# Two-layer masked graph attention over 4096 nodes with residual connections

A Trainium2 kernel in raw Bass, and a series of changes to it. Each change is traced through the code, then its result is given.

Each layer walks eight chunks of 512 query nodes, and each chunk takes 32 steps of 128 key nodes. In a layer 0 step TensorE writes scores into one of two PSUM buffers, ScalarE takes their Exp into one of two `probs` slots, GpSimd and VectorE add up the softmax denominators of the two heads, and TensorE accumulates the weighted values in `weighted`. During chunk c, TensorE and VectorE also prepare chunk c + 1: VectorE converts the adjacency to a mask, TensorE forms rough scores, and VectorE reduces them to row maxima that TensorE and ScalarE move into `q_low`. Layer 1 runs a similar pipeline with rings of four buffers and a leaky-ReLU score. The engines run their own instruction streams, and counting semaphores raised by `then_inc` and awaited by `wait_ge` order them.

## The inputs

The reference program's inputs, by name, type and shape:

~~~text
x: float32 [4096, 128]
adj: int32 [4096, 4096]
L0_gnn_Wq: float32 [128, 128]
L0_gnn_Wk: float32 [128, 128]
L0_gnn_Wv: float32 [128, 128]
L0_gnn_weightr: float32 [128, 128]
L0_gnn_weightd: float32 [128, 128]
L0_gnn_bias: float32 [128]
L1_gnn_weight: float32 [128, 128]
L1_gnn_weight_a1: float32 [128, 1]
L1_gnn_weight_a2: float32 [128, 1]
~~~

## The kernel

This version passes the check below. Parts that the changes do not touch are left out, as marked.

~~~python
from contextlib import ExitStack
import concourse.bass as bass
from concourse import mybir
from concourse.alu_op_type import AluOpType as ALU
F32 = mybir.dt.float32
F32R = mybir.dt.float32r
BF16 = mybir.dt.bfloat16
I32 = mybir.dt.int32
ACT = mybir.ActivationFunctionType
AX = mybir.AxisListType
P = 128
N = 4096
D = 128
HEADS = 2
DH = D // HEADS
CH = 512
NCH = N // CH
NT = N // P
TPC = CH // P
GROUPS = N // CH
UNITS = TPC * GROUPS
STAGES = 4
EPS = 1e-5
MASKED = -float(2 ** 53)
SCALE = float(DH) ** -0.5
SLOPE0 = 0.01
SLOPE1 = 0.2
LOWEST = -3.0e38
FIRST_UNIT, LAST_UNIT = 4, 28
FIRST_TOP, LAST_TOP = 3, 25
AHEAD = 3
def spread(count, first, last, m):
    return [v for v in range(count) if first + v * (last - first + 1) // count == m]
def halves_at(m):
    return spread(HEADS * UNITS, FIRST_UNIT, LAST_UNIT, m)
def tops_at(m):
    return spread(UNITS, FIRST_TOP, LAST_TOP, m)
def need(engine, semaphore, value):
    if not isinstance(value, int) or value > 0:
        engine.wait_ge(semaphore, value)
def over_chunks(body):
    def run(engine):
        body(0, 0)
        with engine.Fori(0, (NCH - 2) // 2) as i:
            body(i * 2 + 1, 1)
            body(i * 2 + 2, 0)
        body(NCH - 1, (NCH - 1) % 2)
    return run
def build(nc, x, adj, wq, wk, wv, wo, bias, w1, a12, out):
    q_dram = nc.dram_tensor("q_scaled", (D, N), F32, kind="Internal").ap()
    f1_dram = nc.dram_tensor("f1", (NT, P), F32, kind="Internal").ap()
    x1_dram = nc.dram_tensor("x1", (P, NT, D), F32, kind="Internal").ap()
    mask_dram = nc.dram_tensor("mask", (NCH, P, TPC, N), BF16, kind="Internal").ap()
    with ExitStack() as keep:
        def sb(name, shape, dt, ctx=keep):
            return ctx.enter_context(nc.sbuf_tensor(name, shape, dt))
# ... lines 57 to 69 left out
        shared["nodes_ready"] = keep.enter_context(nc.semaphore("nodes_ready"))
# ... lines 71 to 74 left out
def aggregate(nc, T, tiles):
    for t in tiles:
        last = nc.vector.bn_aggr(T["moments"][:, t, :], T["stats"][:, t, :])
    return last
# ... lines 79 to 89 left out
def chained(dve, semaphore):
    count = [0]
    def chain(instruction):
        count[0] += 1
        instruction.then_inc(semaphore, 1)
        dve.wait_ge(semaphore, count[0])
    return chain
def layer0(nc, ctx, T, x, adj, wq, wk, wv, wo, bias, q_dram, mask_dram, x1_dram):
    def sb(name, shape, dt):
        return ctx.enter_context(nc.sbuf_tensor(name, shape, dt))
    def sem(name):
        return ctx.enter_context(nc.semaphore("l0_" + name))
# ... lines 102 to 131 left out
    scores = [ctx.enter_context(nc.psum_tensor(f"scores{b}", [P, HEADS, CH], F32)) for b in range(2)]
    rough = ctx.enter_context(nc.psum_tensor("rough", [P, HEADS, CH], F32))
    weighted = ctx.enter_context(nc.psum_tensor("weighted", [P, CH], F32))
    misc = ctx.enter_context(nc.psum_tensor("misc", [P, CH], F32))
# ... lines 136 to 161 left out
    NORM_PARTS = [range(2 * TPC), range(2 * TPC, NT)]
    LAG = 2
    PER_GROUP = TPC * HEADS
    NEPI = 5
    with nc.Block() as block:
        @block.sync
        def _(sp):
# ... lines 169 to 171 left out
            sp.dma_start(bias_all[:], bias.partition_broadcast(P)).then_inc(b_loaded, 16)
            def load_adjacency(c, units=range(UNITS)):
                for u in units:
                    g, j = u // TPC, u % TPC
                    if not (isinstance(c, int) and c == 0):
                        sp.wait_ge(mask_done, c * UNITS + (u - STAGES + 1))
                    elif j < TPC - 1:
                        need(sp, pool_converted, (g - 1) * (TPC - 1) + (j + 1))
                    else:
                        need(sp, dve_converted, g)
                    rows = adj_t[bass.ds(c * TPC + j, 1), :, g * CH:(g + 1) * CH]
                    sp.dma_start(staged[:, u % STAGES, :],
                                 rows.rearrange("o p m -> (o p) m")).then_inc(adj_loaded[u % STAGES], 16)
            def load_q(c):
                need(sp, q_low_done, c * HEADS)
                for h in range(HEADS):
                    for twice in range(2):
                        sp.dma_start(q_raw[twice * DH:(twice + 1) * DH, h, :],
                                     q_dram[h * DH:(h + 1) * DH, bass.ts(c, CH)]).then_inc(q_raw_loaded, 16)
            load_adjacency(0, range(2 * STAGES))
            sp.wait_ge(q_stored, 16)
            load_q(0)
            load_adjacency(0, range(2 * STAGES, UNITS))
            sp.wait_ge(q_stored, 16 * NCH)
            def chunk(c, par):
                sp.wait_ge(mask_done, (c + 1) * UNITS)
                sp.dma_start(mask_dram[bass.ds(c, 1)].rearrange("o p t m -> (o p) t m"),
                             mask[:, par]).then_inc(mask_stored, 16)
                if not isinstance(c, int) or c + 1 < NCH:
                    load_q(c + 1)
                    load_adjacency(c + 1)
                elif c == NCH - 1:
                    sp.wait_ge(scores_done, c * NT)
                    sp.wait_ge(x1_stored, (NCH - 2) * 16)
                    before = (NCH - 2) * CH
                    sp.dma_start(nodes1[:, 0:before], x1_dram.rearrange("p t d -> p (t d)")[:, 0:before]
                                 ).then_inc(T["nodes_ready"], 16)
                if not isinstance(c, int) or c > 0:
                    store_x1(c - 1)
                load_x(c)
            def store_x1(e):
# ... lines 213 to 215 left out
                if isinstance(e, int) and e >= NCH - 2:
                    sp.dma_start(nodes1[:, e * CH:(e + 1) * CH], y[:]).then_inc(T["nodes_ready"], 16)
            def load_x(e):
                need(sp, x1_stored, e * 16)
# ... lines 220 to 228 left out
        def _(pool):
# ... lines 230 to 241 left out
            for g in range(GROUPS):
                for j in range(TPC - 1):
                    pool.wait_ge(adj_loaded[j], (g + 1) * 16)
                    need(pool, pool_converted, g * (TPC - 1) + j)
                    nc.gpsimd.tensor_scalar(mask[:, 0, j, g * CH:(g + 1) * CH], staged[:, j, :],
                                            0.0, MASKED, ALU.is_le, ALU.mult).then_inc(pool_converted, 1)
            pool.wait_ge(pool_converted, GROUPS * (TPC - 1))
            def chunk(c, par):
                for m in range(NT):
                    pool.wait_ge(exp_done, c * NT + (m + 1))
                    if m == 0:
                        need(pool, den_done, c)
                        nc.gpsimd.tensor_tensor(sums[:, 0, :], probs[:, 0, 0, :],
                                                ones[:, 0:1].broadcast_to([P, CH]), ALU.mult).then_inc(sum_done[0], 1)
                    else:
                        pool.wait_ge(sum_done[0], c * NT + m)
                        nc.gpsimd.tensor_tensor(sums[:, 0, :], sums[:, 0, :], probs[:, m % 2, 0, :],
                                                ALU.add).then_inc(sum_done[0], 1)
            over_chunks(chunk)(pool)
        @block.scalar
        def _(act):
            def round_q(c, par):
                act.wait_ge(q_raw_loaded, (c + 1) * 64)
                for h in range(HEADS):
                    nc.scalar.activation(q_high[h][:, par, :], q_raw[:, h, :],
                                         ACT.Copy).then_inc(q_high_done, 1)
            for h in range(HEADS):
                for twice in range(2):
                    act.dma_start(w_k[:, h, twice * DH:(twice + 1) * DH],
                                  wk[:, h * DH:(h + 1) * DH]).then_inc(w_loaded, 16)
            act.dma_start(w_q[:], wq).then_inc(w_loaded, 16)
            act.dma_start(w_v[:], wv).then_inc(w_loaded, 16)
            def root(part):
                tiles = NORM_PARTS[part]
                some = slice(tiles[0], tiles[-1] + 1)
                act.wait_ge(var_ready, part + 1)
                nc.scalar.activation(T["std"][:, some], T["newton"][:, some], ACT.Sqrt).then_inc(sqrt_done, 1)
            def relu_turned(k):
                act.wait_ge(turned, k + 1)
                need(act, projected, 4 * (k - 1))
                nc.scalar.activation(ht[:, k % 2, :], ps_t[:], ACT.Relu).then_inc(ht_ready, 1)
            root(0)
            relu_turned(0)
            for k in range(NCH):
                cols = slice(k * CH, (k + 1) * CH)
                for h in range(HEADS):
                    act.wait_ge(projected, 4 * k + h + 1)
                    nc.scalar.activation(k_split[h][:, cols], ps_k[h], ACT.Copy).then_inc(k_high_done, 1)
                    nc.scalar.activation(k_one[h][0:DH, cols], ps_k[h][0:DH, :],
                                         ACT.Copy).then_inc(k_one_done, 1)
                if k == 0:
                    root(1)
                act.wait_ge(projected, 4 * k + 3)
                need(act, q_stored, 16 * k)
                nc.scalar.activation(y[:], ps_q, ACT.Copy, scale=SCALE).then_inc(q_done, 1)
                act.wait_ge(q_done, k + 1)
                act.dma_start(q_dram[:, cols], y[:]).then_inc(q_stored, 16)
                if k + 1 < NCH:
                    relu_turned(k + 1)
                act.wait_ge(projected, 4 * k + 4)
                nc.scalar.activation(values[:, k * TPC:(k + 1) * TPC, :].rearrange("p t d -> p (t d)"),
                                     ps_v, ACT.Copy).then_inc(v_done, 1)
                if k == 1:
                    round_q(0, 0)
            def max_rows(c, par):
                act.wait_ge(max_turned, c + 1)
                for h in range(HEADS):
                    nc.scalar.activation(q_low[h][DH:DH + 1, par, :], rough[DH:DH + 1, h, :],
                                         ACT.Copy).then_inc(max_row, 1)
            max_rows(0, 0)
            def chunk(c, par):
                first = isinstance(c, int) and c == 0
                more = not isinstance(c, int) or c + 1 < NCH
                for m in range(NT):
                    s = c * NT + m
                    act.wait_ge(scores_done, s + 1)
                    need(act, pv_done, s - 1)
                    need(act, sum_done[0], s - 1)
                    need(act, sum_done[1], s - 1)
                    nc.scalar.activation(probs[:, m % 2], scores[m % 2][:], ACT.Exp).then_inc(exp_done, 1)
                    if m == 0 and not first:
                        act.wait_ge(pv_done, c * NT)
                        nc.scalar.activation(attended[:], weighted[:], ACT.Copy).then_inc(attended_done, 1)
                    if more and m == 1:
                        round_q(c + 1, 1 - par)
                    if more and m == NT - 2:
                        max_rows(c + 1, 1 - par)
            over_chunks(chunk)(act)
            act.wait_ge(pv_done, NCH * NT)
            nc.scalar.activation(attended[:], weighted[:], ACT.Copy).then_inc(attended_done, 1)
        @block.vector
        def _(dve):
            chain = chained(dve, norm_chain)
            nc.vector.memset(ones[:], 1.0).then_inc(consts, 1)
            nc.vector.memset(neg_max[:].bitcast(F32), 0.0).then_inc(consts, 1)
            def norm(part):
                tiles = NORM_PARTS[part]
# ... lines 339 to 347 left out
            def centre(k):
                need(dve, turned, k - 1)
                for j in range(TPC):
                    t = k * TPC + j
                    last = nc.vector.tensor_scalar(centred[:, k % 2, j * P:(j + 1) * P], nodes[:, t, :],
                                                   T["moments"][:, t, 0:1], T["rstd"][:, t:t + 1],
                                                   ALU.subtract, ALU.mult)
                last.then_inc(centred_ready, 1)
            def convert(c, par, u):
                if u == UNITS:
                    nc.vector.memset(pause[:], 0.0)
                    return
                g, j = u // TPC, u % TPC
                dve.wait_ge(adj_loaded[u % STAGES], (c * GROUPS + (g + 1)) * 16)
                nc.vector.tensor_scalar(mask[:, par, j, g * CH:(g + 1) * CH], staged[:, u % STAGES, :],
                                        0.0, MASKED, ALU.is_le, ALU.mult).then_inc(mask_done, 1)
            def top_of(c, par, u):
                g, j = u // TPC, u % TPC
                dve.wait_ge(mask_done, c * UNITS + (u + 1))
                dve.wait_ge(rough_done, (c * UNITS + (u + 1)) * HEADS)
                convert(c, par, u + 1)
                for h in range(HEADS):
                    bank = rough_banks[(HEADS * u + h) % 3]
                    nc.vector.tensor_tensor_reduce(
                        out=bank, in0=bank, in1=mask[:, par, j, g * CH:(g + 1) * CH],
                        scale=1.0, scalar=LOWEST, op0=ALU.add, op1=ALU.max,
                        accum_out=row_max[:, h, j, g:g + 1]).then_inc(rough_read, 1)
            def maxima(c):
                dve.wait_ge(rough_read, (c + 1) * UNITS * HEADS)
                nc.vector.tensor_reduce(top[:], row_max[:].rearrange("p h j g -> p (h j) g"), AX.X,
                                        ALU.max).then_inc(max_done, 1)
                dve.wait_ge(max_done, c * 2 + 1)
                nc.vector.tensor_scalar(neg_max[:, :, DH], top[:], -1.0, None,
                                        ALU.mult).then_inc(max_done, 1)
            def lower_q(c, par):
                for h in range(HEADS):
# ... lines 384 to 387 left out
            def convert_first(g):
                j = TPC - 1
                dve.wait_ge(adj_loaded[j], (g + 1) * 16)
                nc.vector.tensor_scalar(mask[:, 0, j, g * CH:(g + 1) * CH], staged[:, j, :],
                                        0.0, MASKED, ALU.is_le, ALU.mult).then_inc(dve_converted, 1)
            def top_first(v):
                u, h = v // HEADS, v % HEADS
# ... lines 395 to 397 left out
                else:
                    dve.wait_ge(dve_converted, g + 1)
                dve.wait_ge(rough_done, v + 1)
                bank = rough_banks[v % 3]
                nc.vector.tensor_tensor_reduce(
# ... lines 403 to 409 left out
            for k in range(NCH + LAG):
# ... lines 411 to 413 left out
                for h in range(HEADS):
                    if k < NCH:
                        cols = slice(k * CH, (k + 1) * CH)
                        dve.wait_ge(k_high_done, HEADS * k + h + 1)
                        nc.vector.tensor_tensor(k_split[h][DH:P, cols], ps_k[h][DH:P, :],
                                                k_split[h][DH:P, cols].bitcast(F32),
                                                ALU.subtract).then_inc(k_done, 1)
                    for v in halves[2 + 2 * h:4 + 2 * h]:
                        top_first(v)
# ... lines 423 to 428 left out
                if k == 1:
                    lower_q(0, 0)
            dve.wait_ge(pool_converted, GROUPS * (TPC - 1))
            dve.wait_ge(dve_converted, GROUPS)
            nc.vector.memset(pause[:], 0.0).then_inc(mask_done, UNITS)
            dve.wait_ge(consts, 2)
            maxima(0)
            nc.vector.memset(y_act[:], 0.0).then_inc(epilogue, NEPI)
            def sum_head1(c, m):
                dve.wait_ge(exp_done, c * NT + (m + 1))
                if m == 0:
                    need(dve, den_done, c)
                    nc.vector.tensor_copy(sums[:, 1, :], probs[:, 0, 1, :]).then_inc(sum_done[1], 1)
                else:
                    dve.wait_ge(sum_done[1], c * NT + m)
                    nc.vector.tensor_tensor(sums[:, 1, :], sums[:, 1, :], probs[:, m % 2, 1, :],
                                            ALU.add).then_inc(sum_done[1], 1)
            def finish(e):
                before = (e + 1) * NEPI
                dve.wait_ge(den_done, e + 1)
                nc.vector.reciprocal(rden[:], misc[:, 0:HEADS * TPC]).then_inc(epilogue, 1)
                dve.wait_ge(x_rows_loaded, (e + 1) * 32)
                dve.wait_ge(out_done, e + 1)
                dve.wait_ge(epilogue, before + 1)
                for h in range(HEADS):
                    for j in range(TPC):
                        cols = slice(j * P, (j + 1) * P)
                        last = nc.vector.scalar_tensor_tensor(
                            y[:, cols], rough[:, h, cols], rden[:, h * TPC + j:h * TPC + j + 1],
                            y[:, cols] if h else bias_all[:], ALU.mult, ALU.add)
                    last.then_inc(epilogue, 1)
                    dve.wait_ge(epilogue, before + (2 + h))
                nc.vector.scalar_tensor_tensor(y_act[:], y[:], SLOPE0, y[:], ALU.mult,
                                               ALU.max).then_inc(epilogue, 1)
                dve.wait_ge(epilogue, before + 4)
                nc.vector.tensor_tensor(y[:], x_rows[:], y_act[:], ALU.add).then_inc(epilogue, 1)
                dve.wait_ge(epilogue, before + NEPI)
                for j in range(TPC):
                    last = nc.vector.bn_stats(row_stats[:, j, :], y[:, j * P:(j + 1) * P])
                last.then_inc(stats1_done, 1)
                dve.wait_ge(stats1_done, 2 * e + 1)
                nc.vector.tensor_scalar(T["stats"][:, bass.ds(e * TPC, TPC), :], row_stats[:], 1.0, None,
                                        ALU.mult).then_inc(stats1_done, 1)
            def chunk(c, par):
                first = isinstance(c, int) and c == 0
                more = not isinstance(c, int) or c + 1 < NCH
                for m in range(NT):
                    if m > 0:
                        sum_head1(c, m - 1)
                    if m == 2 and not first:
                        finish(c - 1)
                    if m == 3 and more:
                        need(dve, scores_done, c * NT)
                        lower_q(c + 1, 1 - par)
                    if more:
                        if m == FIRST_UNIT:
                            need(dve, mask_stored, c * 16)
                            convert(c + 1, 1 - par, 0)
                        for v in halves_at(m):
                            if v % HEADS == HEADS - 1:
                                top_of(c + 1, 1 - par, v // HEADS)
                        if m == LAST_UNIT + 1:
                            maxima(c + 1)
                    elif m == 8:
                        dve.wait_ge(stats1_done, 2 * (NCH - 1))
                        aggregate(nc, T, range(NT - TPC))
                sum_head1(c, NT - 1)
            over_chunks(chunk)(dve)
            finish(NCH - 1)
        @block.tensor
        def _(pe):
            pe.wait_ge(ident_made, 6)
            pe.wait_ge(consts, 2)
            pe.wait_ge(w_loaded, 16 * 6)
            pe.wait_ge(b_loaded, 16)
            def turn(k):
                pe.wait_ge(centred_ready, k + 1)
                need(pe, ht_ready, k)
                for j in range(TPC):
                    cols = slice(j * P, (j + 1) * P)
                    last = nc.tensor.transpose(ps_t[:, cols], centred[:, k % 2, cols], ident[:])
                last.then_inc(turned, 1)
            def rough_scores(c, par, v):
                u, h = v // HEADS, v % HEADS
                g, j = u // TPC, u % TPC
                if v >= 3:
                    pe.wait_ge(rough_read, c * UNITS * HEADS + (v - 2))
                nc.tensor.matmul(rough_banks[v % 3], q_high[h][:, par, j * P:(j + 1) * P],
                                 k_split[h][:, g * CH:(g + 1) * CH], start=True,
                                 stop=True).then_inc(rough_done, 1)
            def turn_maxima(c):
                pe.wait_ge(max_done, (c + 1) * 2)
                for h in range(HEADS):
                    for j in range(TPC):
                        last = nc.tensor.matmul(rough[0:DH + 1, h, j * P:(j + 1) * P],
                                                neg_max[:, h * TPC + j, :], ident_r[:], start=True,
                                                stop=True)
                last.then_inc(max_turned, 1)
            turn(0)
            for k in range(NCH + LAG):
                halves = list(range(max(k - LAG, 0) * PER_GROUP, max(k - LAG + 1, 0) * PER_GROUP))
                if k == LAG:
                    pe.wait_ge(q_high_done, HEADS)
                if k == NCH:
                    pe.wait_ge(k_done, HEADS * NCH)
                for v in halves[:2]:
                    rough_scores(0, 0, v)
                if k < NCH:
                    pe.wait_ge(ht_ready, k + 1)
                for h in range(HEADS):
                    if k < NCH:
                        need(pe, k_done, HEADS * (k - 1) + h + 1)
                        need(pe, k_one_done, HEADS * (k - 1) + h + 1)
                        nc.tensor.matmul(ps_k[h], w_k[:, h, :], ht[:, k % 2, :], start=True,
                                         stop=True).then_inc(projected, 1)
                    for v in halves[2 + h:3 + h]:
                        rough_scores(0, 0, v)
                if k + 1 < NCH:
                    turn(k + 1)
                for v in halves[4:5]:
                    rough_scores(0, 0, v)
                if k < NCH:
                    need(pe, q_done, k)
                    nc.tensor.matmul(ps_q, w_q[:], ht[:, k % 2, :], start=True, stop=True).then_inc(projected, 1)
                for v in halves[5:6]:
                    rough_scores(0, 0, v)
                if k < NCH:
                    need(pe, v_done, k)
                    for j in range(TPC):
                        cols = slice(j * P, (j + 1) * P)
                        last = nc.tensor.matmul(ps_v[:, cols], ht[:, k % 2, cols], w_v[:], start=True, stop=True)
                    last.then_inc(projected, 1)
                for v in halves[6:]:
                    rough_scores(0, 0, v)
            pe.wait_ge(k_one_done, HEADS * NCH)
            pe.wait_ge(v_done, NCH)
            turn_maxima(0)
            def score(c, par, m):
                s = c * NT + m
                keys = slice(m * P, (m + 1) * P)
                bank = scores[m % 2]
                if m == 0:
# ... lines 571 to 575 left out
                if m == 0:
                    pe.wait_ge(mask_done, (c + 1) * UNITS)
                for j in range(TPC):
                    for h in range(HEADS):
# ... lines 580 to 588 left out
            def weigh(c, m):
                pe.wait_ge(exp_done, c * NT + (m + 1))
                for h in range(HEADS):
                    last = nc.tensor.matmul(weighted[h * DH:(h + 1) * DH, :],
                                            values[:, m, h * DH:(h + 1) * DH], probs[:, m % 2, h, :],
                                            start=(m == 0), stop=(m == NT - 1))
                last.then_inc(pv_done, 1)
            def denominators(e):
# ... lines 597 to 604 left out
                last.then_inc(den_done, 1)
            def project(e):
                pe.wait_ge(x_rows_loaded, (e + 1) * 32)
                for h in range(HEADS):
                    dims = slice(h * DH, (h + 1) * DH)
                    for j in range(TPC):
                        cols = slice(j * P, (j + 1) * P)
                        last = nc.tensor.matmul(rough[:, h, cols], attended[dims, cols],
                                                w_now[dims, :], start=True, stop=True)
                last.then_inc(out_done, 1)
            def chunk(c, par):
                first = isinstance(c, int) and c == 0
                more = not isinstance(c, int) or c + 1 < NCH
                for m in range(NT):
                    score(c, par, m)
                    if more:
                        if m == FIRST_UNIT:
                            pe.wait_ge(q_high_done, (c + 2) * HEADS)
                            if not first:
                                pe.wait_ge(epilogue, (c + 1) * NEPI)
                        if m == NT - 2:
                            turn_maxima(c + 1)
                        for v in halves_at(m)[:1]:
                            rough_scores(c + 1, 1 - par, v)
                    if m == 0 and not first:
                        weigh(c - 1, NT - 1)
                    if m == 1 and not first:
                        denominators(c - 1)
                        pe.wait_ge(attended_done, c)
                        project(c - 1)
                    if m > 0:
                        weigh(c, m - 1)
                    if more:
                        for v in halves_at(m)[1:]:
                            rough_scores(c + 1, 1 - par, v)
            over_chunks(chunk)(pe)
            weigh(NCH - 1, NT - 1)
            denominators(NCH - 1)
            pe.wait_ge(attended_done, NCH)
            project(NCH - 1)
def layer1(nc, ctx, T, w1, a12, mask_dram, x1_dram, f1_dram, out):
    def sb(name, shape, dt):
        return ctx.enter_context(nc.sbuf_tensor(name, shape, dt))
    def sem(name):
        return ctx.enter_context(nc.semaphore("l1_" + name))
# ... lines 650 to 656 left out
    RING = 4
# ... lines 658 to 682 left out
    scores = [ctx.enter_context(nc.psum_tensor(f"e{b}", [P, CH], F32)) for b in range(RING)]
    weighted = ctx.enter_context(nc.psum_tensor("weighted1", [P, CH], F32))
    misc = ctx.enter_context(nc.psum_tensor("misc1", [P, CH], F32))
    rows = ctx.enter_context(nc.psum_tensor("rows", [P, CH], F32))
    ps_f = ctx.enter_context(nc.psum_tensor("ps_f", [P, CH], F32))
# ... lines 688 to 705 left out
    def mask_loads(c, par):
        return (c + (2 - par)) // 2 * 16
    NSH = 7
    NEPI = 2
    out_t = out.rearrange("(t p) d -> p t d", p=P)
    with nc.Block() as block:
# ... lines 712 to 737 left out
            def chunk(c, par):
                first = isinstance(c, int) and c == 0
                more = not isinstance(c, int) or c + 1 < NCH
                if more:
                    if first:
                        sp.wait_ge(centred_ready, NCH)
                    load_mask(c + 1, 1 - par)
                    load_f1(c + 1, 1 - par)
                if not first:
                    store(c - 1)
                load_x1(c)
# ... lines 749 to 752 left out
        def _(pool):
            def chunk(c, par):
                for m in range(NT):
                    pool.wait_ge(exp_done, c * NT + (m + 1))
                    if m == 0:
                        need(pool, den_done, c)
                        nc.gpsimd.tensor_tensor(sums[:], probs[:, 0, :],
                                                ones[:, 0:1].broadcast_to([P, CH]), ALU.mult).then_inc(sum_done, 1)
                    else:
                        pool.wait_ge(sum_done, c * NT + m)
                        nc.gpsimd.tensor_tensor(sums[:], sums[:], probs[:, m % RING, :],
                                                ALU.add).then_inc(sum_done, 1)
            over_chunks(chunk)(pool)
        @block.scalar
        def _(act):
            act.wait_ge(var_ready, 1)
            nc.scalar.activation(T["std"][:], T["newton"][:], ACT.Sqrt).then_inc(sqrt_done, 1)
            for k in range(NCH):
                cols = slice(k * CH, (k + 1) * CH)
                act.wait_ge(turned, k + 1)
                need(act, projected, 3 * (k - 1))
                nc.scalar.activation(ht[:, k % 2, :], ps_t[k % 2][:], ACT.Relu).then_inc(ht_ready, 1)
                act.wait_ge(projected, 3 * k + 3)
                nc.scalar.activation(f2_all[:, cols], ps_f2[:], ACT.Copy).then_inc(all_done, 1)
            def copy_shift(c, par):
                act.wait_ge(shift_turned, c + 1)
                nc.scalar.activation(shift_row[0:2, par, :], rows[0:2, :], ACT.Copy).then_inc(shift_copied, 1)
            act.wait_ge(consts, 2)
            copy_shift(0, 0)
            act.wait_ge(f_scaled, 2)
            def relu_of(c, par, m):
                if m == 0:
                    act.wait_ge(f1_loaded[par], mask_loads(c, par))
                need(act, arg_done, c * NT + (m - RING + 1))
                nc.scalar.activation(relu[:, m % RING, :], f1_now[:, par, :], ACT.Relu,
                                     bias=f2_relu[:, m:m + 1], scale=1.0 - SLOPE1).then_inc(relu_done, 1)
# ... lines 789 to 791 left out
                need(act, pv_done, s - RING + 1)
                need(act, sum_done, s - RING + 1)
                nc.scalar.activation(probs[:, m % RING, :], arg[:, m % RING, :], ACT.Exp,
                                     bias=f2_exp[:, m:m + 1]).then_inc(exp_done, 1)
            for m in range(AHEAD):
                relu_of(0, 0, m)
            def chunk(c, par):
                first = isinstance(c, int) and c == 0
                more = not isinstance(c, int) or c + 1 < NCH
                for m in range(NT):
                    if m + AHEAD < NT:
                        relu_of(c, par, m + AHEAD)
                    elif more:
                        relu_of(c + 1, 1 - par, m + AHEAD - NT)
                    if more and m == LAST_TOP + 2:
                        copy_shift(c + 1, 1 - par)
                    exp_of(c, m)
                    if m == 0 and not first:
                        act.wait_ge(pv_done, c * NT)
                        nc.scalar.activation(attended[:], weighted[:], ACT.Copy).then_inc(attended_done, 1)
            over_chunks(chunk)(act)
            act.wait_ge(pv_done, NCH * NT)
            nc.scalar.activation(attended[:], weighted[:], ACT.Copy).then_inc(attended_done, 1)
        @block.vector
        def _(dve):
            chain = chained(dve, norm_chain)
            nc.vector.memset(ones_r[:].bitcast(F32), 1.0).then_inc(consts, 1)
            nc.vector.memset(shift_row[:].bitcast(F32), 0.0).then_inc(consts, 1)
            aggregate(nc, T, range(NT - TPC, NT)).then_inc(stats_done, 1)
            dve.wait_ge(stats_done, 1)
            norm_factors(nc, dve, T, range(NT), 0, chain, sqrt_done, var_ready)
            dve.wait_ge(w_turned, 1)
            nc.vector.tensor_copy(w_ht[:], rows[:, 0:P]).then_inc(w_copied, 1)
            dve.wait_ge(w_turned, 2)
            nc.vector.tensor_copy(w_f[:], ps_f[:, 0:2]).then_inc(w_copied, 1)
            dve.wait_ge(w_copied, 2)
            nc.vector.tensor_scalar(w_f2all[:], ones[:], w_f[:, 1:2], None, ALU.mult).then_inc(w_folded, 1)
            def centre(k):
                need(dve, turned, k - 1)
                for j in range(TPC):
                    t = k * TPC + j
                    last = nc.vector.tensor_scalar(centred[:, k % 2, j * P:(j + 1) * P], nodes[:, t, :],
                                                   T["moments"][:, t, 0:1], T["rstd"][:, t:t + 1],
                                                   ALU.subtract, ALU.mult)
                last.then_inc(centred_ready, 1)
            def top_waits(c, par, units, first):
                for u in units:
                    if u % GROUPS == 0:
                        dve.wait_ge(mask_loaded[par][u // GROUPS], mask_loads(c, par))
                if units:
                    need(dve, top_done, c * UNITS + (first + len(units) - 4))
            def top_of(c, par, u, slot):
                j, g = u // GROUPS, u % GROUPS
                nc.vector.tensor_tensor_reduce(
                    out=junk[:, slot % 4, :], in0=f2_all[:, g * CH:(g + 1) * CH],
                    in1=mask[:, 1 - par, j, g * CH:(g + 1) * CH],
                    scale=1.0, scalar=LOWEST, op0=ALU.add, op1=ALU.max,
                    accum_out=row_max[:, j, g:g + 1]).then_inc(top_done, 1)
            dve.wait_ge(T["nodes_ready"], 48)
            centre(0)
            centre(1)
            for k in range(NCH):
                tiles = slice(k * TPC, (k + 1) * TPC)
                dve.wait_ge(projected, 3 * k + 1)
                nc.vector.tensor_copy(values[:, tiles, :].rearrange("p t d -> p (t d)"),
                                      ps_h[:]).then_inc(h_done, 1)
                dve.wait_ge(projected, 3 * k + 2)
                nc.vector.tensor_copy(f_col[:, tiles, :].rearrange("p t f -> p (t f)"),
                                      ps_f[:, 0:2 * TPC]).then_inc(f_done, 1)
                if k + 2 < NCH:
                    centre(k + 2)
# ... lines 863 to 868 left out
            dve.wait_ge(f1_turned, 1)
            nc.vector.tensor_copy(f1_rows[:], rows[0:NT, 0:P]).then_inc(f1_ready, 1)
            dve.wait_ge(all_done, NCH)
            for j in range(TPC):
                u = j * GROUPS + GROUPS - 1
                top_waits(0, 0, [u], (GROUPS - 1) * TPC + j)
                top_of(0, 0, u, (GROUPS - 1) * TPC + j)
            dve.wait_ge(f_done, NCH)
            nc.vector.tensor_scalar(f2_relu[:], f_col[:, :, 1], 1.0 - SLOPE1, None, ALU.mult).then_inc(f_scaled, 1)
            nc.vector.tensor_scalar(f2_exp[:], f_col[:, :, 1], SLOPE1, None, ALU.mult).then_inc(f_scaled, 1)
            def shift_of(c):
                steps = [0]
# ... lines 881 to 884 left out
                f1 = f_col[:, bass.ds(c * TPC, TPC), 0]
                dve.wait_ge(top_done, (c + 1) * UNITS)
                step(nc.vector.tensor_reduce(tops[:, 0, :], row_max[:], AX.X, ALU.max))
                step(nc.vector.tensor_tensor(tops[:, 1, :], tops[:, 0, :], f1, ALU.add))
# ... lines 889 to 898 left out
            def finish(e):
                dve.wait_ge(den_done, e + 1)
                nc.vector.reciprocal(rden[:], misc[:, 0:TPC]).then_inc(epilogue, 1)
                dve.wait_ge(out_turned, e + 1)
                dve.wait_ge(x1_loaded, (e + 1) * 16)
                dve.wait_ge(epilogue, (e + 1) * NEPI + 1)
                for j in range(TPC):
                    cols = slice(j * P, (j + 1) * P)
                    last = nc.vector.scalar_tensor_tensor(result[:, cols], rows[:, cols], rden[:, j:j + 1],
                                                          x1_rows[:, cols],
                                                          ALU.mult, ALU.add)
                last.then_inc(epilogue, 1)
            def chunk(c, par):
                first = isinstance(c, int) and c == 0
                more = not isinstance(c, int) or c + 1 < NCH
                for m in range(NT):
                    if m == 6 and not first:
                        finish(c - 1)
                    tops = tops_at(m) if more else []
                    dve.wait_ge(relu_done, c * NT + (m + 1))
                    dve.wait_ge(scores_done, c * NT + (m + 1))
                    top_waits(c + 1, 1 - par, tops, tops[0] if tops else 0)
                    need(dve, exp_done, c * NT + (m - RING + 1))
                    nc.vector.tensor_tensor(arg[:, m % RING, :], scores[m % RING][:], relu[:, m % RING, :],
                                            ALU.add).then_inc(arg_done, 1)
                    for u in tops:
                        top_of(c + 1, 1 - par, u, u)
                    if more and m == LAST_TOP + 1:
                        shift_of(c + 1)
# ... lines 928 to 930 left out
        def _(pe):
            pe.wait_ge(w_loaded, 32)
            nc.tensor.transpose(rows[:, 0:P], w_h[:], ident[:]).then_inc(w_turned, 1)
            pe.wait_ge(w_copied, 1)
            nc.tensor.matmul(ps_f[:, 0:2], w_ht[:], a_col[:], start=True, stop=True).then_inc(w_turned, 1)
            pe.wait_ge(w_folded, 1)
            def turn(k):
                pe.wait_ge(centred_ready, k + 1)
                need(pe, ht_ready, k - 1)
                for j in range(TPC):
                    cols = slice(j * P, (j + 1) * P)
                    last = nc.tensor.transpose(ps_t[k % 2][:, cols], centred[:, k % 2, cols], ident[:])
                last.then_inc(turned, 1)
            turn(0)
            for k in range(NCH):
                if k + 1 < NCH:
                    turn(k + 1)
                pe.wait_ge(ht_ready, k + 1)
                need(pe, h_done, k)
                for j in range(TPC):
                    cols = slice(j * P, (j + 1) * P)
                    last = nc.tensor.matmul(ps_h[:, cols], ht[:, k % 2, cols], w_h[:], start=True, stop=True)
                last.then_inc(projected, 1)
                need(pe, f_done, k)
                for j in range(TPC):
                    last = nc.tensor.matmul(ps_f[:, 2 * j:2 * j + 2], ht[:, k % 2, j * P:(j + 1) * P], w_f[:],
                                            start=True, stop=True)
                last.then_inc(projected, 1)
                need(pe, all_done, k)
                nc.tensor.matmul(ps_f2[:], w_f2all[:], ht[:, k % 2, :], start=True,
                                 stop=True).then_inc(projected, 1)
            def turn_shift(c):
                pe.wait_ge(shift_done, (c + 1) * NSH)
# ... lines 964 to 968 left out
            pe.wait_ge(f_done, NCH)
            nc.tensor.transpose(rows[0:NT, 0:P], f_col[:, :, 0], ident[:]).then_inc(f1_turned, 1)
            pe.wait_ge(f1_ready, 1)
            turn_shift(0)
# ... lines 973 to 984 left out
            def weigh(c, m):
                pe.wait_ge(exp_done, c * NT + (m + 1))
                nc.tensor.matmul(weighted[:], values[:, m, :], probs[:, m % RING, :], start=(m == 0),
                                 stop=(m == NT - 1)).then_inc(pv_done, 1)
# ... lines 989 to 1003 left out
            def chunk(c, par):
                first = isinstance(c, int) and c == 0
                more = not isinstance(c, int) or c + 1 < NCH
                for m in range(NT):
                    if m + AHEAD < NT:
                        score(c, par, m + AHEAD)
                    elif more:
                        score(c + 1, 1 - par, m + AHEAD - NT)
                    if more and m == LAST_TOP + 2:
                        turn_shift(c + 1)
                    if m == 0 and not first:
                        weigh(c - 1, NT - 1)
                    if m == 1 and not first:
                        denominators(c - 1)
                        pe.wait_ge(attended_done, c)
                    if m > 0:
                        weigh(c, m - 1)
                    if m == 2 and not first:
                        turn_out(c - 1)
# ... lines 1023 to 1027 left out
def kernel(x, adj, L0_gnn_Wq, L0_gnn_Wk, L0_gnn_Wv, L0_gnn_weightr, L0_gnn_weightd, L0_gnn_bias,
# ... lines 1029 to 1040 left out
    args = [nc.dram_tensor(n, a.shape, mybir.dt.from_np(a.dtype), kind="ExternalInput").ap()
            for n, a in arrays.items()]
    out = nc.dram_tensor("out", (N, D), F32, kind="ExternalOutput").ap()
# ... lines 1044 to 1047 left out
~~~

## The check

Each version is built for the chip and then run in the instruction-level simulator with its race detector on. The run must end, and the outputs must be finite and agree with the reference within bounds. A version can fail by a data race (a PSUM bank conflict among them), a semaphore race, a deadlock, NaN or inf, wrong values, a read of memory that it has not written, or a refusal by the build. The simulator fills memory that was never written with NaN and refuses most reads of bytes that still belong to an earlier tile.

## Change 1, to the kernel above

~~~diff
--- before.py
+++ after.py
@@ -26,7 +26,8 @@
 SLOPE0 = 0.01
 SLOPE1 = 0.2
 LOWEST = -3.0e38
-FIRST_UNIT, LAST_UNIT = 4, 28
+FIRST_UNIT, LAST_UNIT = 4, 29
+TURN = LAST_UNIT + 2
 FIRST_TOP, LAST_TOP = 3, 25
 AHEAD = 3
 def spread(count, first, last, m):
@@ -194,13 +195,15 @@
             load_adjacency(0, range(2 * STAGES, UNITS))
             sp.wait_ge(q_stored, 16 * NCH)
             def chunk(c, par):
+                more = not isinstance(c, int) or c + 1 < NCH
+                if more:
+                    load_q(c + 1)
                 sp.wait_ge(mask_done, (c + 1) * UNITS)
                 sp.dma_start(mask_dram[bass.ds(c, 1)].rearrange("o p t m -> (o p) t m"),
                              mask[:, par]).then_inc(mask_stored, 16)
-                if not isinstance(c, int) or c + 1 < NCH:
-                    load_q(c + 1)
+                if more:
                     load_adjacency(c + 1)
-                elif c == NCH - 1:
+                else:
                     sp.wait_ge(scores_done, c * NT)
                     sp.wait_ge(x1_stored, (NCH - 2) * 16)
                     before = (NCH - 2) * CH
@@ -361,17 +364,28 @@
                 dve.wait_ge(adj_loaded[u % STAGES], (c * GROUPS + (g + 1)) * 16)
                 nc.vector.tensor_scalar(mask[:, par, j, g * CH:(g + 1) * CH], staged[:, u % STAGES, :],
                                         0.0, MASKED, ALU.is_le, ALU.mult).then_inc(mask_done, 1)
-            def top_of(c, par, u):
-                g, j = u // TPC, u % TPC
-                dve.wait_ge(mask_done, c * UNITS + (u + 1))
-                dve.wait_ge(rough_done, (c * UNITS + (u + 1)) * HEADS)
-                convert(c, par, u + 1)
-                for h in range(HEADS):
-                    bank = rough_banks[(HEADS * u + h) % 3]
+            def tops(c, par, halves, m):
+                summed = m == 0
+                for v in halves:
+                    u, h = v // HEADS, v % HEADS
+                    g, j = u // TPC, u % TPC
+                    if h == 0:
+                        dve.wait_ge(mask_done, c * UNITS + (u + 1))
+                    dve.wait_ge(rough_done, c * UNITS * HEADS + (v + 1))
+                    if h == 0 and u + 1 < UNITS:
+                        convert(c, par, u + 1)
+                    elif not summed:
+                        sum_head1(c - 1, m - 1)
+                        summed = True
+                    else:
+                        nc.vector.memset(pause[:], 0.0)
+                    bank = rough_banks[v % 3]
                     nc.vector.tensor_tensor_reduce(
                         out=bank, in0=bank, in1=mask[:, par, j, g * CH:(g + 1) * CH],
                         scale=1.0, scalar=LOWEST, op0=ALU.add, op1=ALU.max,
                         accum_out=row_max[:, h, j, g:g + 1]).then_inc(rough_read, 1)
+                if not summed:
+                    sum_head1(c - 1, m - 1)
             def maxima(c):
                 dve.wait_ge(rough_read, (c + 1) * UNITS * HEADS)
                 nc.vector.tensor_reduce(top[:], row_max[:].rearrange("p h j g -> p (h j) g"), AX.X,
@@ -473,7 +487,8 @@
                 first = isinstance(c, int) and c == 0
                 more = not isinstance(c, int) or c + 1 < NCH
                 for m in range(NT):
-                    if m > 0:
+                    halves = halves_at(m) if more else []
+                    if m > 0 and not halves:
                         sum_head1(c, m - 1)
                     if m == 2 and not first:
                         finish(c - 1)
@@ -484,9 +499,8 @@
                         if m == FIRST_UNIT:
                             need(dve, mask_stored, c * 16)
                             convert(c + 1, 1 - par, 0)
-                        for v in halves_at(m):
-                            if v % HEADS == HEADS - 1:
-                                top_of(c + 1, 1 - par, v // HEADS)
+                        if halves:
+                            tops(c + 1, 1 - par, halves, m)
                         if m == LAST_UNIT + 1:
                             maxima(c + 1)
                     elif m == 8:
@@ -622,7 +636,7 @@
                             pe.wait_ge(q_high_done, (c + 2) * HEADS)
                             if not first:
                                 pe.wait_ge(epilogue, (c + 1) * NEPI)
-                        if m == NT - 2:
+                        if m == TURN:
                             turn_maxima(c + 1)
                         for v in halves_at(m)[:1]:
                             rough_scores(c + 1, 1 - par, v)
~~~

The change interleaves `sum_head1` with the rough-score reductions in a new `tops`, stretches `LAST_UNIT` to 29, moves `turn_maxima` to `TURN`, and issues `load_q(c + 1)` before the mask store. Two things are to be checked: whether `sum_head1` runs exactly once per step and early enough for the `sum_done[1]` waits, and whether `turn_maxima` at `TURN` and `max_rows` at `NT - 2` wait without a cycle.

`halves_at(m)` spreads 64 halves over steps 4 to 29, two or three each. Every such list reaches `elif not summed` in `tops`: at its first odd half, or at half 62, where `u + 1` is 32. The other steps above 0 have empty lists and call `sum_head1(c, m - 1)` in `chunk`, and `sum_head1(c, NT - 1)` follows the loop, so each step's slice is summed once. ScalarE's Exp of step m needs `sum_done[1]` only through step m - 2, which VectorE issues by its step m - 1, where the rough halves awaited ahead of it stand behind no later product than `weigh(c, m - 2)`.

The spare `nc.vector.memset(pause[:], 0.0)` falls at halves 7, 17, 27, 39, 49, 59 and 63. The matmul of half 63 awaited 61 reductions, the last of half 60, issued after the memset of 59, so the closest pair is ordered.

VectorE runs `maxima(c + 1)` at step 30, behind a sum that needs Exp 29. TensorE's `turn_maxima(c + 1)` at step 31 awaits that `max_done`. ScalarE's `max_rows`, behind Exp 30, awaits `max_turned`. No link needs Exp 31, and `weigh(c, 30)` behind them needs Exp 30, so the chain has no cycle.

Verdict: it passes the check.

Result: the version passed the check.

## Change 2, on top of change 1

~~~diff
--- before.py
+++ after.py
@@ -327,7 +327,7 @@
                         nc.scalar.activation(attended[:], weighted[:], ACT.Copy).then_inc(attended_done, 1)
                     if more and m == 1:
                         round_q(c + 1, 1 - par)
-                    if more and m == NT - 2:
+                    if more and m == TURN:
                         max_rows(c + 1, 1 - par)
             over_chunks(chunk)(act)
             act.wait_ge(pv_done, NCH * NT)
@@ -357,9 +357,6 @@
                                                    ALU.subtract, ALU.mult)
                 last.then_inc(centred_ready, 1)
             def convert(c, par, u):
-                if u == UNITS:
-                    nc.vector.memset(pause[:], 0.0)
-                    return
                 g, j = u // TPC, u % TPC
                 dve.wait_ge(adj_loaded[u % STAGES], (c * GROUPS + (g + 1)) * 16)
                 nc.vector.tensor_scalar(mask[:, par, j, g * CH:(g + 1) * CH], staged[:, u % STAGES, :],
~~~

The change moves ScalarE's `max_rows(c + 1, 1 - par)` from step `NT - 2` to step `TURN`, and deletes the `u == UNITS` branch of `convert`. Two things are to be checked: whether every remaining call of `convert` passes a `u` below `UNITS`, and whether `max_row` is raised for the next chunk without any engine waiting on a later step of another.

Two calls of `convert` are printed. `convert(c + 1, 1 - par, 0)` stands at step `FIRST_UNIT`, and `convert(c, par, u + 1)` stands in `tops` under `if h == 0 and u + 1 < UNITS`. Even halves 0 to 60 pass 1 to 31, and half 62, with `u + 1` at 32, takes another branch. So `u` runs from 0 to 31, `mask_done` rises by 32 per chunk, and the deleted branch had no caller.

`TURN` is 31, so `max_rows(c + 1, 1 - par)` runs once per chunk with a successor and raises `max_row` by 2. It follows Exp 31, which needs `score(c, par, 31)`, `weigh(c, 29)` and the sums through step 29. TensorE emits that score before `turn_maxima(c + 1)`, which awaits `maxima(c + 1)` of VectorE's step 30. None of these awaits Exp 31 or `max_row`, so `max_turned` arrives.

`project(c)` next rewrites `rough` after `attended_done`, raised by a ScalarE copy queued behind `max_rows`. The Trainium skill's PSUM page calls that queue strict FIFO, so the row is read first.

Verdict: it passes the check.

Result: the version passed the check.

## Change 3, on top of change 2

~~~diff
--- before.py
+++ after.py
@@ -484,8 +484,7 @@
                 first = isinstance(c, int) and c == 0
                 more = not isinstance(c, int) or c + 1 < NCH
                 for m in range(NT):
-                    halves = halves_at(m) if more else []
-                    if m > 0 and not halves:
+                    if m > 0:
                         sum_head1(c, m - 1)
                     if m == 2 and not first:
                         finish(c - 1)
~~~

The change drops the assignment of `halves` from VectorE's `chunk` and calls `sum_head1(c, m - 1)` there at every step after the first. Two things are to be checked: whether each step's `probs` slice is added to `sums[:, 1, :]` exactly once per chunk, and whether the `halves` that `chunk` tests and passes to `tops` is the list `halves_at(m)` of that step.

`chunk` now calls `sum_head1(c, m - 1)` at every step from 1, and `tops` still calls `sum_head1(c - 1, m - 1)`, where its `c` is the chunk's `c + 1`. A step with m above 1 that enters `tops` therefore adds one `probs` slice twice. At step 0 neither call is made, so this fault cannot show there.

`chunk` no longer assigns `halves`, so Python finds the name in `_(dve)`, as the loop `for k in range(NCH + LAG):` left it. By the formula that TensorE's loop prints, pass k = 9 leaves halves 56 to 63. At step 0 of chunk 0 `if halves:` is true, and `tops` starts with unit 28 of chunk 1, awaiting `mask_done` at 32 + 29 = 61.

The start-up memset supplied 32. The rest comes from `convert`, whose calls all stand behind this wait in the same VectorE stream, so VectorE waits for itself. `sum_head1(0, 0)` of step 1 is never issued: ScalarE's Exp 2 parks on `sum_done[1]` at 1, `weigh(0, 2)` parks on that Exp, and `load_adjacency(1)` parks on `mask_done` at 33.

Verdict: it deadlocks.

Result: the version deadlocked.

~~~text
DeadlockException: Deadlock detected!
simulate(): machine quiescent with 43 timeline(s) still parked — deadlock:
  core 0 I-143: parked on SemWait { wait: SyncWait { sync_type: semaphore, id: 133, ant_name: Some("l0_mask"), wait_mode: sem_ge_imm, wait_value: Some(33), wait_reg: None }, receive_overhead_ns: 0 }
  core 0 I-1621: parked on SemWait { wait: SyncWait { sync_type: semaphore, id: 146, ant_name: Some("l0_sum1"), wait_mode: sem_ge_imm, wait_value: Some(1), wait_reg: None }, receive_overhead_ns: 8 }
  core 0 I-1624: parked on DeviceAcquire { device: Engine { engine: Activation, component: WAIT_STAGE }, role: OTHER, parts: DeviceParts { mask: 65535, mode: 0 } }
[cut]
~~~
